# A change to a kernel

A Trainium2 kernel in Tile for eight cores. Each change is traced through the code before it is run; then its result is given, and at the end why.

## The inputs

From the reference program:

~~~python
kernel_name = 'mk_seq_postln_d1_jaxref_r4_962933'
~~~

The reference program's inputs, by name, type and shape, before any split over the cores:

~~~text
L0_attn_x: bfloat16 [1, 4096, 256]
L0_attn_Wqkv: bfloat16 [256, 768]
L0_attn_bqkv: bfloat16 [768]
L0_attn_gamma_q: bfloat16 [256]
L0_attn_beta_q: bfloat16 [256]
L0_attn_gamma_k: bfloat16 [256]
L0_attn_beta_k: bfloat16 [256]
L0_attn_Wo: bfloat16 [256, 256]
L0_attn_bo: bfloat16 [256]
L0_ffn_sg_w: bfloat16 [512, 256]
L0_ffn_su_w: bfloat16 [512, 256]
L0_ffn_sd_w: bfloat16 [256, 512]
L0_ffn_router_w: bfloat16 [8, 256]
L0_ffn_routing_bias: bfloat16 [8]
L0_ffn_wg: bfloat16 [8, 512, 256]
L0_ffn_wu: bfloat16 [8, 512, 256]
L0_ffn_wd: bfloat16 [8, 256, 512]
~~~

## The kernel

This version passes the check below.

~~~python
import ml_dtypes
import numpy as np
import concourse.bass as bass
import concourse.tile as tile
from concourse import mybir
from concourse.dve_ops import TENSOR_MUL_SAT
BF = mybir.dt.bfloat16
F32 = mybir.dt.float32
ACTF = mybir.ActivationFunctionType
OP = mybir.AluOpType
RANKS = ("core_a", "core_b", "hbm")
P = 128
NT = 4
H = 16
D = 16
G = D + 1
WSH = 384
WEX = 3072
def input_shard_spec():
    return {
        "L0_attn_x": (None, RANKS, None),
        "L0_ffn_sg_w": (RANKS, None),
        "L0_ffn_su_w": (RANKS, None),
        "L0_ffn_sd_w": (RANKS, None),
        "L0_ffn_wg": (RANKS, None, None),
        "L0_ffn_wu": (RANKS, None, None),
        "L0_ffn_wd": (RANKS, None, None),
    }
def _const_table():
    p = np.arange(P)[:, None]
    m = np.arange(P)[None, :]
    cols = {}
    cols["ident"] = (p == m)
    cols["causal"] = (p <= m)
    cols["strict"] = (p < m)
    cols["ones"] = np.ones((P, P))
    cols["fold"] = (p % 16 == m % 16)
    cols["row0"] = (p == 0) & (m >= 0)
    cols["block"] = np.repeat((p // 16 == np.arange(8)[None, :])[:, :, None], G, 2).reshape(P, 8 * G)
    offs, parts, at = {}, [], 0
    for k, v in cols.items():
        offs[k] = (at, v.shape[1])
        at += v.shape[1]
        parts.append(np.asarray(v, np.float32))
    return np.concatenate(parts, 1).astype(ml_dtypes.bfloat16), offs
def _rank_table():
    r = np.arange(8)[:, None, None]
    p = np.arange(P)[None, :, None]
    m = np.arange(P)[None, None, :]
    return ((p % 16 == m % 16) & (p // 16 < r)).astype(ml_dtypes.bfloat16).reshape(8 * P, P)
def kernel(tc: tile.TileContext, ins: dict, outs: list) -> None:
    nc = tc.nc
    out = outs[0]
    x = ins["L0_attn_x"]
    pid = nc.partition_id()
    tab, offs = _const_table()
    ctab = nc.inline_tensor(tab, name="ctab")
    rtab = nc.inline_tensor(_rank_table(), name="rtab")
    par = np.stack([(np.arange(P) // 16) % 2 == 0, (np.arange(P) // 16) % 2 == 1], 1).astype(np.float32)
    ptab = nc.inline_tensor(par, name="ptab")
    p = np.arange(P)[:, None]
    FH = mybir.dt.float16
    i8 = nc.inline_tensor(
        np.concatenate(
            [
                np.arange(8)[None, :] + 0 * p,
                512 * np.arange(8)[None, :] + 0 * p,
                p // 16 == np.arange(8)[None, :],
                2 * (np.arange(NT)[None, :] * P + p),
            ],
            1,
        ).astype(np.float32),
        name="i8",
    )
    io = nc.inline_tensor(
        np.concatenate([np.arange(P)[None, :] % 16 + 0 * p, np.arange(256)[None, :] + 0 * p], 1).astype(np.float16),
        name="io",
    )
    V, S, T, GP = nc.vector, nc.scalar, nc.tensor, nc.gpsimd
    import contextlib
    with contextlib.ExitStack() as st:
        cst = st.enter_context(tc.sbuf_pool(name="cst", bufs=1))
        wk = st.enter_context(tc.sbuf_pool(name="wk", bufs=2))
        psA = st.enter_context(tc.psum_pool(name="psA", bufs=4))
        psB = st.enter_context(tc.psum_pool(name="psB", bufs=4))
        def ct(shape, dt, name):
            return cst.tile(shape, dt, name=name)
        xs = ct([P, NT, 256], BF, "xs")
        wqkv = ct([P, 2, 768], BF, "wqkv")
        C = ct([P, tab.shape[1]], BF, "C")
        nc.sync.dma_start(out=xs[:], in_=x[0].rearrange("(b p) c -> p b c", p=P))
        nc.scalar.dma_start(out=C[:], in_=ctab[:, :])
        nc.sync.dma_start(out=wqkv[:], in_=ins["L0_attn_Wqkv"][:, :].rearrange("(h p) n -> p h n", p=P))
        pq = ct([P, 2], F32, "parq")
        nc.scalar.dma_start(out=pq[:], in_=ptab[:, :])
        bq = ct([P, 768], BF, "bq")
        V.memset(bq[:], 0.0)
        nc.scalar.dma_start(out=bq[0:1, :], in_=ins["L0_attn_bqkv"][:].unsqueeze(0))
        gq = ct([P, 4, 2], BF, "gq")
        for i, n in enumerate(["gamma_q", "beta_q"]):
            nc.scalar.dma_start(
                out=gq[:, i, :],
                in_=ins["L0_attn_" + n][:].rearrange("(h p) -> p h", p=P),
                allow_slow_non_contiguous=True,
            )
        gk = ct([P, 2, 256], BF, "gk")
        for i, n in enumerate(["gamma_k", "beta_k"]):
            nc.scalar.dma_start(out=gk[:, i, :], in_=ins["L0_attn_" + n][:].partition_broadcast(P))
        wgn = ct([P, 4, 256], BF, "wgn")
        wun = ct([P, 4, 256], BF, "wun")
        wdn = ct([P, 2, 512], BF, "wdn")
        nc.sync.dma_start(out=wgn[:], in_=ins["L0_ffn_wg"][0].rearrange("(b p) c -> p b c", p=P))
        nc.sync.dma_start(out=wun[:], in_=ins["L0_ffn_wu"][0].rearrange("(b p) c -> p b c", p=P))
        nc.sync.dma_start(out=wdn[:], in_=ins["L0_ffn_wd"][0].rearrange("(b p) c -> p b c", p=P))
        sgu = ct([P, 256], BF, "sgu")
        nc.sync.dma_start(out=sgu[0:64, :], in_=ins["L0_ffn_sg_w"][:, :])
        nc.sync.dma_start(out=sgu[64:128, :], in_=ins["L0_ffn_su_w"][:, :])
        sdn = ct([32, 512], BF, "sdn")
        nc.sync.dma_start(out=sdn[:], in_=ins["L0_ffn_sd_w"][:, :])
        wo = ct([P, 2, 256], BF, "wo")
        nc.sync.dma_start(out=wo[:], in_=ins["L0_attn_Wo"][:, :].rearrange("(h p) n -> p h n", p=P))
        bo = ct([P, 256], BF, "bo")
        V.memset(bo[:], 0.0)
        nc.sync.dma_start(out=bo[0:1, :], in_=ins["L0_attn_bo"][:].unsqueeze(0))
        rwn = ct([8, 256], BF, "rwn")
        nc.sync.dma_start(out=rwn[:], in_=ins["L0_ffn_router_w"][:, :])
        rbb = ct([P, 8], BF, "rbb")
        nc.sync.dma_start(out=rbb[:], in_=ins["L0_ffn_routing_bias"][:].partition_broadcast(P))
        rm = ct([P, P], BF, "rm")
        nc.sync.dma_start(out=rm[:], in_=rtab[bass.ds(pid * P, P), :])
        i8s = ct([P, 28], F32, "i8s")
        nc.sync.dma_start(out=i8s[:], in_=i8[:, :])
        iota8, e512, blk8, tok = i8s[:, 0:8], i8s[:, 8:16], i8s[:, 16:24], i8s[:, 24:28]
        ios = ct([P, 384], FH, "ios")
        nc.sync.dma_start(out=ios[:], in_=io[:, :])
        iom, ioc = ios[:, 0:P], ios[:, P:384]
        def cc_(k):
            a, n = offs[k]
            return C[:, a : a + n]
        ident = cc_("ident")
        s16 = ct([16, 2 * 8 * G], BF, "s16")
        sall = ct([P, 2 * 8 * G], BF, "sall")
        wmine = ct([P, WEX + WSH], BF, "wmine")
        wall = ct([P, 8, WEX + WSH], BF, "wall")
        ymine = ct([P, NT, 256], BF, "ymine")
        yall = ct([P, 8, NT, 256], BF, "yall")
        cc = st.enter_context(
            tc.collective(
                replica_groups=[list(range(8))],
                shared_outs=[sall[:], wall[:], yall[:]],
                sems=3,
            )
        )
        sem_s, sem_w, sem_y = cc.sems
        yT = ct([P, 4096, 2], BF, "yT")
        GP.memset(yT[:], 0.0)
        xT = ct([P, 2, 512], BF, "xT")
        for hf in range(2):
            tp = psB.tile([P, 512], BF, name="tp", tag="b")
            for tb in range(NT):
                T.transpose(tp[:, tb * P : (tb + 1) * P], xs[:, tb, hf * P : (hf + 1) * P], ident)
            if hf == 0:
                V.tensor_copy(xT[:, hf, :], tp[:])
            else:
                S.copy(xT[:, hf, :], tp[:])
        vaug = ct([P, NT, H, G], BF, "vaug")
        V.memset(vaug[:], 1.0)
        qn = ct([P, NT, 256], BF, "qn")
        kn = ct([P, NT, 256], BF, "kn")
        for tb in range(NT):
            ts = slice(tb * P, (tb + 1) * P)
            qk = psA.tile([P, 512], F32, name="qk", tag="a")
            T.matmul(qk[:], cc_("row0"), bq[:, 0:512], start=True, stop=False)
            T.matmul(qk[:], xT[:, 0, ts], wqkv[:, 0, 0:512], start=False, stop=False)
            T.matmul(qk[:], xT[:, 1, ts], wqkv[:, 1, 0:512], start=False, stop=True)
            vp = psB.tile([P, 256], F32, name="vp", tag="b")
            T.matmul(vp[:], cc_("row0"), bq[:, 512:768], start=True, stop=False)
            T.matmul(vp[:], xT[:, 0, ts], wqkv[:, 0, 512:768], start=False, stop=False)
            T.matmul(vp[:], xT[:, 1, ts], wqkv[:, 1, 512:768], start=False, stop=True)
            S.copy(vaug[:, tb, :, 0:D], vp[:].rearrange("p (h g) -> p h g", h=H))
            bs = wk.tile([P, 2, 6], F32, name="bs")
            mv = wk.tile([P, 2, 2], F32, name="mv")
            for i in range(2):
                V.bn_stats(bs[:, i, :], qk[:, i * 256 : (i + 1) * 256])
                V.bn_aggr(mv[:, i, :], bs[:, i, :])
            rs = wk.tile([P, 2], F32, name="rs")
            S.activation(rs[:], mv[:, :, 1], ACTF.Sqrt, scale=256.0 / 255.0)
            V.tensor_scalar(rs[:], rs[:], 1e-6, None, OP.add)
            V.reciprocal(rs[:], rs[:])
            nm = wk.tile([P, 2], F32, name="nm")
            V.scalar_tensor_tensor(nm[:], mv[:, :, 0], -1.0, rs[:], OP.mult, OP.mult)
            S.activation(qn[:, tb, :], qk[:, 0:256], ACTF.Identity, bias=nm[:, 0:1], scale=rs[:, 0:1])
            V.tensor_scalar(kn[:, tb, :], qk[:, 256:512], mv[:, 1, 0:1], rs[:, 1:2], OP.subtract, OP.mult)
            V.tensor_tensor(kn[:, tb, :], kn[:, tb, :], gk[:, 0, :], OP.mult)
            V.tensor_tensor(kn[:, tb, :], kn[:, tb, :], gk[:, 1, :], OP.add)
            V.tensor_tensor(kn[:, tb, :], kn[:, tb, :], kn[:, tb, :], OP.mult)
        kvl = ct([P, NT, 2, 8 * G], BF, "kvl")
        kvp = [psA.tile([P, 8 * G], F32, name="kvp", tag="a") for _ in range(2)]
        for tb in range(NT):
            for hf in range(2):
                T.matmul(
                    kvp[hf][:],
                    kn[:, tb, hf * P : (hf + 1) * P],
                    vaug[:, tb, hf * 8 : hf * 8 + 8, :],
                    start=tb == 0,
                    stop=tb == NT - 1,
                    skip_group_check=True,
                )
                V.tensor_tensor(kvl[:, tb, hf, :], kvp[hf][:], cc_("block"), OP.mult)
        sp = psB.tile([P, 2 * 8 * G], F32, name="sp", tag="b")
        T.matmul(sp[:], cc_("fold"), kvl[:, NT - 1, :, :], start=True, stop=True)
        V.tensor_copy(s16[:], sp[0:16, :])
        inc = cc.remote_dma_broadcast_einops(sall[:], s16[:], remote_sem=sem_s, repeat="R f c -> S (R f) c")
        cc.wait_inc(sem_s, inc, acquire=[sall[:]])
        pieces = []
        for src, base in ((wgn, 0), (wun, 1024)):
            for hf in range(2):
                pieces.append((base + hf * 512, [(src[:, b, hf * P : (hf + 1) * P]) for b in range(4)]))
        for bb in range(2):
            pieces.append((2048 + bb * 512, [wdn[:, j, (2 * bb + i) * P : (2 * bb + i + 1) * P] for i in range(2) for j in range(2)]))
        pieces.append((WEX, [sgu[:, 0:P], sgu[:, P:256]]))
        for n, (base, srcs) in enumerate(pieces):
            tp = psB.tile([P, 512], BF, name="wtp", tag="b")
            for i, s in enumerate(srcs):
                T.transpose(tp[:, i * P : (i + 1) * P], s, ident)
            w = len(srcs) * P
            if n % 2 == 0:
                V.tensor_copy(wmine[:, base : base + w], tp[:, 0:w])
            else:
                S.copy(wmine[:, base : base + w], tp[:, 0:w])
        tp = psB.tile([P, 128], BF, name="wtp2", tag="b")
        for b in range(4):
            T.transpose(tp[:, b * 32 : (b + 1) * 32], sdn[:, b * P : (b + 1) * P], ident[0:32, 0:32])
        V.tensor_copy(wmine[:, WEX + 256 : WEX + 384], tp[:])
        inc = cc.remote_dma_broadcast_einops(wall[:], wmine[:], remote_sem=sem_w, repeat="R p f -> S p R f")
        cc.wait_inc(sem_w, inc, acquire=[wall[:]])
        ab = ct([P, 2, 2, 2], F32, "ab")
        for pr in range(2):
            for i in range(2):
                V.tensor_scalar(ab[:, pr, i, :], gq[:, i, :], pq[:, pr : pr + 1], None, OP.mult)
        qT = ct([P, 2, 2, 512], BF, "qT")
        kT = ct([P, 2, 512], BF, "kT")
        for hf in range(2):
            tp = psB.tile([P, 512], BF, name="tp", tag="b")
            for tb in range(NT):
                T.transpose(tp[:, tb * P : (tb + 1) * P], qn[:, tb, hf * P : (hf + 1) * P], ident)
            for pr in range(2):
                S.activation(
                    qT[:, pr, hf, :], tp[:], ACTF.Square, bias=ab[:, pr, 1, hf : hf + 1], scale=ab[:, pr, 0, hf : hf + 1]
                )
            tp = psB.tile([P, 512], BF, name="tp", tag="b")
            for tb in range(NT):
                T.transpose(tp[:, tb * P : (tb + 1) * P], kn[:, tb, hf * P : (hf + 1) * P], ident)
            V.tensor_copy(kT[:, hf, :], tp[:])
        ops = []
        causal4 = cc_("causal").unsqueeze(1).to_broadcast([P, 4, P])
        for tb in range(NT):
            ts = slice(tb * P, (tb + 1) * P)
            pT = wk.tile([P, H, P], BF, name="pT")
            for j in range(4):
                sc = psA.tile([P, 4, P], F32, name="sc", tag="a")
                rows = slice(32 * j, 32 * j + 32)
                for n in range(4):
                    hf, pr = n // 2, n % 2
                    T.matmul(sc[:, n, :], kT[rows, hf, ts], qT[rows, pr, hf, ts], start=True, stop=True)
                V.tensor_tensor(pT[:, 4 * j : 4 * j + 4, :], sc[:], causal4, OP.mult)
            o = psB.tile([P, H, G], F32, name="o", tag="b")
            ops.append(o)
            for n in range(H):
                j, hf, pr = n // 4, (n % 4) // 2, n % 2
                h = hf * 8 + 2 * j + pr
                T.matmul(o[:, h, :], pT[:, n, :], vaug[:, tb, h, :], start=n == 0, stop=False, skip_group_check=True)
            if tb > 0:
                for hf in range(2):
                    for pr in range(2):
                        T.matmul(
                            o[:, hf * 8 : hf * 8 + 8, :],
                            qT[:, pr, hf, ts],
                            kvl[:, tb - 1, hf, :],
                            start=False,
                            stop=False,
                            skip_group_check=True,
                        )
        rp = psA.tile([P, 2 * 8 * G], F32, name="rp", tag="a")
        T.matmul(rp[:], rm[:], sall[:], start=True, stop=True)
        kvr = ct([P, 2, 8 * G], BF, "kvr")
        for hf in range(2):
            V.tensor_tensor(kvr[:, hf, :], rp[:, hf * 8 * G : (hf + 1) * 8 * G], cc_("block"), OP.mult)
        tp = psB.tile([P, 16], BF, name="rtp", tag="b")
        for hf in range(2):
            T.transpose(tp[:, hf * 8 : hf * 8 + 8], rwn[:, hf * P : (hf + 1) * P], ident[0:8, 0:8])
        rwT = ct([P, 2, 8], BF, "rwT")
        V.tensor_copy(rwT[:], tp[:].rearrange("p (h e) -> p h e", h=2))
        eps = ct([P, 1], F32, "eps")
        V.memset(eps[:], 1e-5)
        x1 = ct([P, NT, 256], F32, "x1")
        hi = ct([P, 512, 2], BF, "hi")
        lo = ct([P, 2, 512], BF, "lo")
        def layernorm(dst, r, eng):
            bs = wk.tile([P, 6], F32, name="lbs")
            mv = wk.tile([P, 2], F32, name="lmv")
            V.bn_stats(bs[:], r)
            V.bn_aggr(mv[:], bs[:])
            rs = wk.tile([P, 1], F32, name="lrs")
            S.activation(rs[:], mv[:, 1:2], ACTF.Sqrt, bias=eps[:])
            V.reciprocal(rs[:], rs[:])
            V.tensor_scalar(dst, r, mv[:, 0:1], rs[:], OP.subtract, OP.mult)
        for tb in range(NT):
            ts = slice(tb * P, (tb + 1) * P)
            o = ops[tb]
            for hf in range(2):
                for pr in range(2):
                    T.matmul(
                        o[:, hf * 8 : hf * 8 + 8, :],
                        qT[:, pr, hf, ts],
                        kvr[:, hf, :],
                        start=False,
                        stop=hf == 1 and pr == 1,
                        skip_group_check=True,
                    )
            z = wk.tile([P, H], F32, name="z")
            V.tensor_scalar(z[:], o[:, :, D], 1e-6, None, OP.add)
            V.reciprocal(z[:], z[:])
            at = wk.tile([P, H, D], BF, name="at")
            V.tensor_tensor(at[:], o[:, :, 0:D], z[:].unsqueeze(2).to_broadcast([P, H, D]), OP.mult)
            tp = psA.tile([P, 256], BF, name="atp", tag="a")
            for hf in range(2):
                T.transpose(tp[:, hf * P : (hf + 1) * P], at[:, hf * 8 : hf * 8 + 8, :], ident)
            aT = wk.tile([P, 2, P], BF, name="aT")
            S.copy(aT[:], tp[:].rearrange("p (h t) -> p h t", h=2))
            pr_ = psA.tile([P, 256], F32, name="prj", tag="a")
            T.matmul(pr_[:], cc_("row0"), bo[:], start=True, stop=False)
            T.matmul(pr_[:], aT[:, 0, :], wo[:, 0, :], start=False, stop=False)
            T.matmul(pr_[:], aT[:, 1, :], wo[:, 1, :], start=False, stop=True)
            r = wk.tile([P, 256], F32, name="r")
            V.tensor_tensor(r[:], pr_[:], xs[:, tb, :], OP.add)
            layernorm(x1[:, tb, :], r[:], V)
            xh = wk.tile([P, 256], BF, name="xh")
            S.copy(xh[:], x1[:, tb, :])
            xl = wk.tile([P, 256], BF, name="xl")
            V.tensor_tensor(xl[:], x1[:, tb, :], xh[:], OP.subtract)
            for src, dst in ((xh, hi[:, ts, :].rearrange("p t h -> p h t")), (xl, lo[:, :, ts])):
                tp = psA.tile([P, 256], BF, name="xtp", tag="a")
                for hf in range(2):
                    T.transpose(tp[:, hf * P : (hf + 1) * P], src[:, hf * P : (hf + 1) * P], ident)
                S.copy(dst, tp[:].rearrange("p (h t) -> p h t", h=2))
        lg = psB.tile([P, NT, 8], F32, name="lg", tag="b")
        for tb in range(NT):
            ts = slice(tb * P, (tb + 1) * P)
            for n, (s, hf) in enumerate([(0, 0), (0, 1), (1, 0), (1, 1)]):
                lhs = hi[:, ts, hf] if s == 0 else lo[:, hf, ts]
                T.matmul(lg[:, tb, :], lhs, rwT[:, hf, :], start=n == 0, stop=n == 3)
        pb = ct([P, NT, 8], F32, "pb")
        V.tensor_tensor(pb[:], lg[:], rbb[:].unsqueeze(1).to_broadcast([P, NT, 8]), OP.add)
        S.activation(pb[:], pb[:], ACTF.Sigmoid)
        mx = ct([P, NT, 8], F32, "mx")
        mi = ct([P, NT, 8], mybir.dt.uint32, "mi")
        for tb in range(NT):
            V.max(mx[:, tb, :], pb[:, tb, :])
            V.max_index(mi[:, tb, :], mx[:, tb, :], pb[:, tb, :])
        mif = ct([P, 2, NT], F32, "mif")
        V.tensor_copy(mif[:], mi[:, :, 0:2].rearrange("p b c -> p c b"))
        oh = ct([P, 2, NT, 8], BF, "oh")
        V.tensor_tensor(
            oh[:],
            iota8.unsqueeze(1).unsqueeze(1).to_broadcast([P, 2, NT, 8]),
            mif[:].unsqueeze(3).to_broadcast([P, 2, NT, 8]),
            OP.is_equal,
        )
        ohs = ct([P, NT, 8], BF, "ohs")
        V.tensor_tensor(ohs[:], oh[:, 0], oh[:, 1], OP.add)
        rk = psB.tile([P, NT + 1, 8], F32, name="rk", tag="b")
        T.matmul(rk[:, 0:NT, :], cc_("strict"), ohs[:], start=True, stop=False, skip_group_check=True)
        for tb in range(NT):
            T.matmul(
                rk[:, tb + 1 :, :],
                cc_("ones"),
                ohs[:, tb, :].unsqueeze(1).to_broadcast([P, NT - tb, 8]),
                start=False,
                stop=tb == NT - 1,
                skip_group_check=True,
            )
        cnt = ct([1, 8], mybir.dt.int32, "cnt")
        V.tensor_scalar(cnt[:], rk[0:1, NT, :], 1.0, None, OP.max)
        R2 = ct([P, NT, 8], F32, "R2")
        V.tensor_tensor(R2[:], rk[:, 0:NT, :], e512.unsqueeze(1).to_broadcast([P, NT, 8]), OP.add)
        pt = ct([P, 2, NT, 8], F32, "pt")
        V.tensor_tensor(pt[:], oh[:], R2[:].unsqueeze(1).to_broadcast([P, 2, NT, 8]), OP.mult)
        pos = ct([P, 8], F32, "pos")
        V.tensor_reduce(pos[:], pt[:], axis=mybir.AxisListType.X, op=OP.add)
        fi = ct([P, 8], mybir.dt.int32, "fi")
        V.tensor_scalar(fi[:], pos[:], 1.0 / 16.0, -0.46875, OP.mult, OP.add)
        fl = ct([P, 8], F32, "fl")
        V.tensor_copy(fl[:], fi[:])
        md = ct([P, 8], F32, "md")
        V.scalar_tensor_tensor(md[:], fl[:], -16.0, pos[:], OP.mult, OP.add)
        FH = mybir.dt.float16
        A = ct([P, 8, P], FH, "A")
        B = ct([P, 8, 256], FH, "B")
        for i in range(8):
            GP.tensor_scalar(A[:, i, :], iom, md[:, i : i + 1], None, OP.is_equal)
            V.tensor_scalar(B[:, i, :], ioc, fl[:, i : i + 1], tok[:, i % NT : i % NT + 1], OP.is_equal, OP.mult)
        ip = psB.tile([P, 256], F32, name="ip", tag="b")
        for i in range(8):
            T.matmul(ip[:], A[:, i, :], B[:, i, :], start=i == 0, stop=i == 7)
        idx = ct([P, 256], mybir.dt.uint16, "idx")
        V.tensor_copy(idx[:], ip[:])
        dd = ct([P, 2, 8, 8], BF, "dd")
        m32 = ct([P, 2, 8], F32, "m32")
        V.tensor_scalar(m32[:, 0, :], fl[:], 32.0, None, OP.mult)
        V.tensor_scalar(m32[:, 1, :], md[:], 2.0, None, OP.mult)
        V.tensor_tensor(
            dd[:],
            blk8.unsqueeze(1).unsqueeze(1).to_broadcast([P, 2, 8, 8]),
            m32[:].unsqueeze(3).to_broadcast([P, 2, 8, 8]),
            OP.mult,
        )
        cp = psB.tile([P, 64], F32, name="cp", tag="b")
        for i in range(2):
            T.matmul(cp[:], cc_("fold"), dd[:, i], start=i == 0, stop=i == 1)
        cidx = ct([P, 64], mybir.dt.uint16, "cidx")
        V.tensor_copy(cidx[:], cp[:])
        sm = ct([P, NT], F32, "sm")
        V.tensor_tensor(sm[:], mx[:, :, 0], mx[:, :, 1], OP.add)
        V.reciprocal(sm[:], sm[:])
        w2 = ct([P, 2, NT], F32, "w2")
        V.tensor_tensor(
            w2[:], mx[:, :, 0:2].rearrange("p b c -> p c b"), sm[:].unsqueeze(1).to_broadcast([P, 2, NT]), OP.mult
        )
        dg = ct([P, 2, NT, P], BF, "dg")
        wB = ct([P, 2, 512, 2], BF, "wB")
        for c in range(2):
            for tb in range(NT):
                V.tensor_scalar(dg[:, c, tb, :], ident, w2[:, c, tb : tb + 1], None, OP.mult)
            wp = psB.tile([P, 512], F32, name="wp", tag="b")
            T.matmul(wp[:], cc_("ones"), dg[:, c], start=True, stop=True)
            S.copy(wB[:, c], wp[:].unsqueeze(2).to_broadcast([P, 512, 2]))
        regs = {}
        for eng, k in ((T, "pe"), (S, "act"), (V, "dve")):
            for e in range(8):
                n = eng.value_load(cnt[0:1, e : e + 1], min_val=1, max_val=512)
                r1, r2 = eng.shape_register(2 * e), eng.shape_register(2 * e + 1)
                eng.move_shape([r1, r2], [[(1, n)], [(2, n)]])
                regs[k, e] = (r1, r2)
        wsg = ct([P, 2, 2, 8, 64], BF, "wsg")
        for hf in range(2):
            for which in range(2):
                a = WEX + hf * P + which * 64
                V.tensor_copy(wsg[:, which, hf], wall[:, :, a : a + 64])
        racc = [psB.tile([P, 2, 256], F32, name="racc", tag="b") for _ in range(2)]
        hT = wk.tile([P, 4, 512], BF, name="hTs")
        for b in range(4):
            gu = []
            for which in range(2):
                ps = psA.tile([P, 512], F32, name="gu", tag="a")
                gu.append(ps)
                for hf in range(2):
                    T.matmul(ps[:], wsg[:, which, hf, 2 * b : 2 * b + 2, :], hi[:, :, hf], start=hf == 0, stop=hf == 1)
            sl = wk.tile([P, 512], BF, name="sl")
            S.activation(sl[:], gu[0][:], ACTF.Silu)
            V.tensor_tensor(hT[:, b, :], gu[1][:], sl[:], OP.mult)
        for tb in range(NT):
            ts = slice(tb * P, (tb + 1) * P)
            for b in range(4):
                rhs = wall[:, :, WEX + 256 + b * 32 : WEX + 288 + b * 32]
                T.matmul(
                    racc[tb // 2][:, tb % 2, :], hT[:, b, ts], rhs,
                    start=b == 0 and tb % 2 == 0, stop=False, skip_group_check=True,
                )
        for e in range(8):
            xe = wk.tile([P, 512, 2], BF, name="xe")
            GP.indirect_copy(xe[:], hi[:], idx[:, e * 32 : e * 32 + 32], True)
            p1, p2 = regs["pe", e]
            a1, a2 = regs["act", e]
            v1, v2 = regs["dve", e]
            hT = wk.tile([P, 4, 512], BF, name="hT")
            for b in range(4):
                gu = []
                for which in range(2):
                    ps = psA.tile([P, 512], F32, name="gu", tag="a")
                    gu.append(ps)
                    for hf in range(2):
                        a = which * 1024 + hf * 512 + b * P
                        T.matmul(
                            ps[:].shape_from_register(p1),
                            wall[:, e, a : a + P],
                            xe[:, :, hf].shape_from_register(p2),
                            start=hf == 0,
                            stop=hf == 1,
                        )
                sl = wk.tile([P, 512], BF, name="sl")
                S.activation(sl[:].shape_from_register(a1), gu[0][:].shape_from_register(a1), ACTF.Silu)
                V.custom_op(
                    TENSOR_MUL_SAT,
                    out=hT[:, b, :].shape_from_register(v1),
                    in0=gu[1][:].shape_from_register(v1),
                    in1=sl[:].shape_from_register(v1),
                    s0=3.3895e38,
                    s1=-3.3895e38,
                )
            for hf in range(2):
                y = psB.tile([P, 512], F32, name="y", tag="b")
                for b in range(4):
                    a = 2048 + b * 256 + hf * P
                    T.matmul(
                        y[:].shape_from_register(p1),
                        wall[:, e, a : a + P],
                        hT[:, b, :].shape_from_register(p1),
                        start=b == 0,
                        stop=b == 3,
                    )
                dst = yT[:, e * 512 : (e + 1) * 512, hf]
                if hf == 0:
                    S.activation(dst.shape_from_register(a2), y[:].shape_from_register(a1), ACTF.Copy)
                else:
                    V.tensor_copy(dst.shape_from_register(v2), y[:].shape_from_register(v1))
        for c in range(2):
            yg = wk.tile([P, 512, 2], BF, name="yg")
            GP.indirect_copy(yg[:], yT[:], cidx[:, c * 32 : c * 32 + 32], True)
            V.tensor_tensor(yg[:], yg[:], wB[:, c], OP.mult)
            for tb in range(NT):
                ts = slice(tb * P, (tb + 1) * P)
                for hf in range(2):
                    T.matmul(
                        racc[tb // 2][:, tb % 2, hf * P : (hf + 1) * P], yg[:, ts, hf], ident,
                        start=False, stop=c == 1 and hf == 1, skip_group_check=True,
                    )
        for tb in range(NT):
            V.tensor_tensor(x1[:, tb, :], racc[tb // 2][:, tb % 2, :], x1[:, tb, :], OP.add)
        for tb in range(NT):
            layernorm(ymine[:, tb, :], x1[:, tb, :], V)
        inc = cc.remote_dma_broadcast_einops(yall[:], ymine[:], remote_sem=sem_y, repeat="R p b c -> S p R b c")
        cc.wait_inc(sem_y, inc, acquire=[yall[:]])
        nc.sync.dma_start(out=out[0].rearrange("(r b p) c -> p r b c", r=8, p=P), in_=yall[:])
~~~

## The check

Each version is built for the chip and then run in the instruction-level simulator with its race detector on. The run must end, and the outputs must be finite and agree with the reference within bounds. A version can fail by a data race, a semaphore race, a deadlock, NaN or inf, wrong values, a read of memory that it has not written, or a refusal by the build. The simulator fills memory that was never written with NaN and refuses most reads of bytes that still belong to an earlier tile. Tile gives a tile its slot at its first write; tiles of one tag take their slots in the order in which the code first writes them, while other ready work may be reordered; a deadlock over slots is found when the kernel is built.

## Change 1, to the kernel above

~~~diff
--- before.py
+++ after.py
@@ -66,20 +66,21 @@
                 np.arange(8)[None, :] + 0 * p,
                 512 * np.arange(8)[None, :] + 0 * p,
                 p // 16 == np.arange(8)[None, :],
-                2 * (np.arange(NT)[None, :] * P + p),
+                np.arange(NT)[None, :] * P + p,
             ],
             1,
         ).astype(np.float32),
         name="i8",
     )
     io = nc.inline_tensor(
-        np.concatenate([np.arange(P)[None, :] % 16 + 0 * p, np.arange(256)[None, :] + 0 * p], 1).astype(np.float16),
+        np.concatenate([np.arange(P)[None, :] % 16 + 0 * p, np.arange(256)[None, :] + 0 * p, p % 16 == np.arange(P)[None, :] % 16], 1).astype(np.float16),
         name="io",
     )
     V, S, T, GP = nc.vector, nc.scalar, nc.tensor, nc.gpsimd
     import contextlib
     with contextlib.ExitStack() as st:
         cst = st.enter_context(tc.sbuf_pool(name="cst", bufs=1))
+        xep = st.enter_context(tc.sbuf_pool(name="xep", bufs=8))
         wk = st.enter_context(tc.sbuf_pool(name="wk", bufs=2))
         psA = st.enter_context(tc.psum_pool(name="psA", bufs=4))
         psB = st.enter_context(tc.psum_pool(name="psB", bufs=4))
@@ -131,9 +132,9 @@
         i8s = ct([P, 28], F32, "i8s")
         nc.sync.dma_start(out=i8s[:], in_=i8[:, :])
         iota8, e512, blk8, tok = i8s[:, 0:8], i8s[:, 8:16], i8s[:, 16:24], i8s[:, 24:28]
-        ios = ct([P, 384], FH, "ios")
+        ios = ct([P, 512], FH, "ios")
         nc.sync.dma_start(out=ios[:], in_=io[:, :])
-        iom, ioc = ios[:, 0:P], ios[:, P:384]
+        iom, ioc, ifold = ios[:, 0:P], ios[:, P:384], ios[:, 384:512]
         def cc_(k):
             a, n = offs[k]
             return C[:, a : a + n]
@@ -152,7 +153,7 @@
             )
         )
         sem_s, sem_w, sem_y = cc.sems
-        yT = ct([P, 4096, 2], BF, "yT")
+        yT = ct([P, 1536, 2], BF, "yT")
         GP.memset(yT[:], 0.0)
         xT = ct([P, 2, 512], BF, "xT")
         for hf in range(2):
@@ -369,19 +370,31 @@
         )
         ohs = ct([P, NT, 8], BF, "ohs")
         V.tensor_tensor(ohs[:], oh[:, 0], oh[:, 1], OP.add)
-        rk = psB.tile([P, NT + 1, 8], F32, name="rk", tag="b")
+        ogt = ct([P, 2, NT, 8], BF, "ogt")
+        V.tensor_tensor(
+            ogt[:],
+            iota8.unsqueeze(1).unsqueeze(1).to_broadcast([P, 2, NT, 8]),
+            mif[:].unsqueeze(3).to_broadcast([P, 2, NT, 8]),
+            OP.is_gt,
+        )
+        rk = psB.tile([P, NT + 2, 8], F32, name="rk", tag="b")
         T.matmul(rk[:, 0:NT, :], cc_("strict"), ohs[:], start=True, stop=False, skip_group_check=True)
         for tb in range(NT):
             T.matmul(
-                rk[:, tb + 1 :, :],
+                rk[:, tb + 1 : NT + 1, :],
                 cc_("ones"),
                 ohs[:, tb, :].unsqueeze(1).to_broadcast([P, NT - tb, 8]),
                 start=False,
-                stop=tb == NT - 1,
+                stop=False,
                 skip_group_check=True,
             )
-        cnt = ct([1, 8], mybir.dt.int32, "cnt")
-        V.tensor_scalar(cnt[:], rk[0:1, NT, :], 1.0, None, OP.max)
+        for i in range(8):
+            T.matmul(
+                rk[:, NT + 1, :], cc_("ones"), ogt[:, i // NT, i % NT, :], start=False, stop=i == 7, skip_group_check=True
+            )
+        cnt = ct([1, 16], mybir.dt.int32, "cnt")
+        V.tensor_scalar(cnt[:, 0:8], rk[0:1, NT, :], 1.0, None, OP.max)
+        V.tensor_copy(cnt[:, 8:16], rk[0:1, NT + 1, :])
         R2 = ct([P, NT, 8], F32, "R2")
         V.tensor_tensor(R2[:], rk[:, 0:NT, :], e512.unsqueeze(1).to_broadcast([P, NT, 8]), OP.add)
         pt = ct([P, 2, NT, 8], F32, "pt")
@@ -398,28 +411,30 @@
         A = ct([P, 8, P], FH, "A")
         B = ct([P, 8, 256], FH, "B")
         for i in range(8):
-            GP.tensor_scalar(A[:, i, :], iom, md[:, i : i + 1], None, OP.is_equal)
+            V.tensor_scalar(A[:, i, :], iom, md[:, i : i + 1], None, OP.is_equal)
             V.tensor_scalar(B[:, i, :], ioc, fl[:, i : i + 1], tok[:, i % NT : i % NT + 1], OP.is_equal, OP.mult)
         ip = psB.tile([P, 256], F32, name="ip", tag="b")
         for i in range(8):
             T.matmul(ip[:], A[:, i, :], B[:, i, :], start=i == 0, stop=i == 7)
-        idx = ct([P, 256], mybir.dt.uint16, "idx")
-        V.tensor_copy(idx[:], ip[:])
-        dd = ct([P, 2, 8, 8], BF, "dd")
-        m32 = ct([P, 2, 8], F32, "m32")
-        V.tensor_scalar(m32[:, 0, :], fl[:], 32.0, None, OP.mult)
-        V.tensor_scalar(m32[:, 1, :], md[:], 2.0, None, OP.mult)
+        idx = ct([P, 257], mybir.dt.uint16, "idx")
+        V.memset(idx[:], 0)
+        V.tensor_copy(idx[:, 0:256], ip[:])
+        off = ct([P, 8], F32, "off")
+        V.tensor_copy(off[:], rk[:, NT + 1, :])
+        R3 = ct([P, NT, 8], F32, "R3")
+        V.tensor_tensor(R3[:], rk[:, 0:NT, :], off[:].unsqueeze(1).to_broadcast([P, NT, 8]), OP.add)
+        V.tensor_tensor(pt[:], oh[:], R3[:].unsqueeze(1).to_broadcast([P, 2, NT, 8]), OP.mult)
+        pc = ct([P, 8], F32, "pc")
+        V.tensor_reduce(pc[:], pt[:], axis=mybir.AxisListType.X, op=OP.add)
+        dd = ct([P, 8, 8], FH, "dd")
         V.tensor_tensor(
-            dd[:],
-            blk8.unsqueeze(1).unsqueeze(1).to_broadcast([P, 2, 8, 8]),
-            m32[:].unsqueeze(3).to_broadcast([P, 2, 8, 8]),
-            OP.mult,
+            dd[:], blk8.unsqueeze(1).to_broadcast([P, 8, 8]), pc[:].unsqueeze(2).to_broadcast([P, 8, 8]), OP.mult
         )
         cp = psB.tile([P, 64], F32, name="cp", tag="b")
-        for i in range(2):
-            T.matmul(cp[:], cc_("fold"), dd[:, i], start=i == 0, stop=i == 1)
-        cidx = ct([P, 64], mybir.dt.uint16, "cidx")
-        V.tensor_copy(cidx[:], cp[:])
+        T.matmul(cp[:], ifold, dd[:], start=True, stop=True)
+        cidx = ct([P, 65], mybir.dt.uint16, "cidx")
+        V.memset(cidx[:], 0)
+        V.tensor_copy(cidx[:, 0:64], cp[:])
         sm = ct([P, NT], F32, "sm")
         V.tensor_tensor(sm[:], mx[:, :, 0], mx[:, :, 1], OP.add)
         V.reciprocal(sm[:], sm[:])
@@ -435,13 +450,16 @@
             wp = psB.tile([P, 512], F32, name="wp", tag="b")
             T.matmul(wp[:], cc_("ones"), dg[:, c], start=True, stop=True)
             S.copy(wB[:, c], wp[:].unsqueeze(2).to_broadcast([P, 512, 2]))
-        regs = {}
+        regs, offr = {}, {}
         for eng, k in ((T, "pe"), (S, "act"), (V, "dve")):
             for e in range(8):
                 n = eng.value_load(cnt[0:1, e : e + 1], min_val=1, max_val=512)
                 r1, r2 = eng.shape_register(2 * e), eng.shape_register(2 * e + 1)
                 eng.move_shape([r1, r2], [[(1, n)], [(2, n)]])
                 regs[k, e] = (r1, r2)
+            if k != "pe":
+                for e in range(8):
+                    offr[k, e] = eng.value_load(cnt[0:1, 8 + e : 9 + e], min_val=0, max_val=1024)
         wsg = ct([P, 2, 2, 8, 64], BF, "wsg")
         for hf in range(2):
             for which in range(2):
@@ -467,9 +485,16 @@
                     racc[tb // 2][:, tb % 2, :], hT[:, b, ts], rhs,
                     start=b == 0 and tb % 2 == 0, stop=False, skip_group_check=True,
                 )
-        for e in range(8):
-            xe = wk.tile([P, 512, 2], BF, name="xe")
-            GP.indirect_copy(xe[:], hi[:], idx[:, e * 32 : e * 32 + 32], True)
+        U32 = mybir.dt.uint32
+        hi32 = hi[:].rearrange("p t h -> p (t h)").bitcast(U32)
+        yT32 = yT[:, 0:1024, :].rearrange("p t h -> p (t h)").bitcast(U32)
+        def dispatch(e):
+            xe = xep.tile([P, 516, 2], BF, name="xe")
+            GP.indirect_copy(
+                xe[:].rearrange("p t h -> p (t h)").bitcast(U32), hi32, idx[:, e * 32 : e * 32 + 33], True
+            )
+            return xe
+        def up(e, xe):
             p1, p2 = regs["pe", e]
             a1, a2 = regs["act", e]
             v1, v2 = regs["dve", e]
@@ -484,7 +509,7 @@
                         T.matmul(
                             ps[:].shape_from_register(p1),
                             wall[:, e, a : a + P],
-                            xe[:, :, hf].shape_from_register(p2),
+                            xe[:, 0:512, hf].shape_from_register(p2),
                             start=hf == 0,
                             stop=hf == 1,
                         )
@@ -498,6 +523,9 @@
                     s0=3.3895e38,
                     s1=-3.3895e38,
                 )
+            return hT
+        def down(e, hT):
+            p1, p2 = regs["pe", e]
             for hf in range(2):
                 y = psB.tile([P, 512], F32, name="y", tag="b")
                 for b in range(4):
@@ -509,15 +537,24 @@
                         start=b == 0,
                         stop=b == 3,
                     )
-                dst = yT[:, e * 512 : (e + 1) * 512, hf]
                 if hf == 0:
-                    S.activation(dst.shape_from_register(a2), y[:].shape_from_register(a1), ACTF.Copy)
+                    S.copy(yT[:, bass.ds(offr["act", e], 512), hf], y[:])
                 else:
-                    V.tensor_copy(dst.shape_from_register(v2), y[:].shape_from_register(v1))
+                    V.tensor_copy(yT[:, bass.ds(offr["dve", e], 512), hf], y[:])
+        xes = [dispatch(e) for e in range(8)]
+        prev = None
+        for e in range(8):
+            h = up(e, xes[e])
+            if prev is not None:
+                down(e - 1, prev)
+            prev = h
+        down(7, prev)
         for c in range(2):
-            yg = wk.tile([P, 512, 2], BF, name="yg")
-            GP.indirect_copy(yg[:], yT[:], cidx[:, c * 32 : c * 32 + 32], True)
-            V.tensor_tensor(yg[:], yg[:], wB[:, c], OP.mult)
+            yg = wk.tile([P, 516, 2], BF, name="yg")
+            GP.indirect_copy(
+                yg[:].rearrange("p t h -> p (t h)").bitcast(U32), yT32, cidx[:, c * 32 : c * 32 + 33], True
+            )
+            V.tensor_tensor(yg[:, 0:512], yg[:, 0:512], wB[:, c], OP.mult)
             for tb in range(NT):
                 ts = slice(tb * P, (tb + 1) * P)
                 for hf in range(2):
~~~

### Trace

1. Hunk by hunk:
   - `i8`: the last four columns become token numbers, not doubled. `io` gains a 128-column fold matrix.
   - `xep` is a new SBUF pool with 8 buffers.
   - `ios` becomes [P,512]; `ifold` is its last 128 columns.
   - `yT` becomes [P,1536,2].
   - `ogt` is new; `rk` gains row NT+1; `cnt` becomes [1,16].
   - `A` moves from GpSimd to VectorE.
   - `idx` becomes [P,257]; `off`, `R3` and `pc` are new; `dd` is fp16 [P,8,8]; `cidx` becomes [P,65].
   - `offr` holds registers on ScalarE and VectorE.
   - `dispatch`, `up` and `down` replace the expert loop. `xe` and `yg` become 516 pairs, gathered as uint32.
   - The evacuation of `y` becomes full width at a register offset in `yT`.

2. Index tables. `io` has 128+256+128 = 512 columns, matching `ios`. Its boolean part becomes 0 or 1 in fp16, and the existing DMA writes `ifold` before any use. Token numbers reach 511, exact in fp16. For expert 3, rank 20: `pos` = 1556, `fl` = 97, `md` = 4, so `ip` places the token at column 97 = 3·32+1, residue 4. Unfilled slots give 0, a valid token. Index range 0..511 fits the 512 words of `hi32`.

3. Does the 33rd index column read unwritten bytes? 516 words need ceil(516/16) = 33 columns. For `e` = 0 the slice is 0:33, whose last column belongs to expert 1. For `e` = 7 it is 224:257, and column 256 holds 0 from `V.memset(idx[:], 0)`. The same memset closes it for `cidx`: the slices are 0:33 and 32:65. Words 512..515 are never read, since `xe[:, 0:512, hf]` and `yg[:, 0:512]` are the readers.

4. PSUM group in `rk`. It spans 6·8·4 = 192 bytes, one bank. The first matmul starts with 128 output partitions. By the Trainium skill's PSUM page this clears the written-bits over the whole bank in all written quadrants. The first `start=False` matmul onto row NT therefore overwrites at `tb` = 0. At `i` = 0 row NT+1 overwrites, and `i` = 1..7 add. The slice `rk[:, tb + 1 : NT + 1, :]` has 4,3,2,1 rows for tb = 0..3, equal to `NT - tb`. Row NT+1 is the number of assignments with expert below e, the exclusive offset.

5. Compact positions. `pc` = rank + `off`, at most 1023, exact in fp16. The old `pt` is read by `pos` before it is overwritten; Tile tracks that write after read. `dd[p,i,b]` = blk8[p,b]·pc[p,i], so `cp` at column i·8+b, partition m, receives `pc` of partition 16b + m%16. Column c·32 + t//16, residue t%16, is what the gather expects. `yT32` has 1024 words, so the range is respected. `R3` and `off` each take one PSUM input on VectorE, which is legal. `A` on VectorE reads SBUF fp16 with an fp32 scalar, also legal.

6. Slots and space. `xep` takes 8·2080 = 16640 bytes after padding; `yT` gives back 10240 and the old `xe` pair 4096. The other growth is under 1 KiB, so the rise is small. `xe` has eight writes in eight slots. `up(e)` writes the `hT` of e while that of e-1 lives, two slots. `down(e-1)` comes before `up(e+1)`, so the slot frees. In psB, two `racc` tiles stay live and two slots serve `y`; `y` for hf = 0 and 1 fill them and each is freed by its evacuation. `rk`, `ip`, `cp` and `wp` need at most four slots, with no reader of `rk` behind a later tile. No cycle appears.

7. Do overlapping writes into `yT` destroy results? Expert e writes [off_e, off_e+512), of which cnt_e columns count. The next expert begins at off_e+cnt_e and overwrites the tail, provided that order holds. Each half stays on one engine (ScalarE for hf 0, VectorE for hf 1), and Tile tracks the write after write. The largest end is 1024+512 = 1536, in bounds. An expert with zero tokens writes one spurious column at off_e, which its successor covers or which lies past 1023. The destination is sound.

8. What does the source of that copy hold? The matmul lines inside `down` are untouched: `y[:].shape_from_register(p1)` and `hT[:, b, :].shape_from_register(p1)`. Register `p1` carries n = max(count, 1). The new reads are `S.copy(yT[:, bass.ds(offr["act", e], 512), hf], y[:])` and the VectorE twin, both over all 512 columns. The removed lines read `y[:].shape_from_register(a1)` and `(v1)`, exactly n columns.

9. Numbers for that read. There are 512 tokens with two choices each, 1024 assignments over eight experts, so the mean n is 128. All eight cannot be 512, since the sum would be 4096. For n = 128 the four matmuls write columns 0..127 of the 2 KiB bank; columns 128..511, 1536 bytes per partition, receive nothing for this tile.

10. Could something else write those columns under this `y`? No memset of `y` exists. `start=b == 0` clears bits and not data by the PSUM page, so the old bytes stay. The slot previously held `wp` (512 fp32), another psB tile, or an earlier `y`, so columns n..511 belong to an earlier tile. The full-width copy reads them; the simulator refuses such a read. The fact that later experts overwrite the `yT` tail does not help, since the refusal falls on the source. This repeats for e = 0, a middle e = 4 and e = 7 whenever n < 512.

11. Remaining places. `up` still uses registers on its reads of `xe`, `gu` and `sl`, and the SwiGLU product reads only n columns. `hT` in `down` is read under `p1`, covered by the `v1` write of the same n. The `offr` loads read `cnt[0:1, 8+e]`, written by the added `V.tensor_copy`. `yT[:, 0:1024]` is filled by the initial memset and the experts. Nothing else fails.

12. Weighing. The routing arithmetic, slots and `yT` order hold. The fault is the full-width read of a partly written `y`, met at expert 0 on every schedule if its count is below 512, and certainly at some expert. The forecast is a refused read of another tile's PSUM bytes, before wrong values could appear. The remaining doubt is whether the ownership check sees the register-limited write as the whole tile.

Verdict before the run: it reads memory that it has not written, or goes out of bounds (chance of passing: 17 in 100).

### Result

The version read memory that it had not written, or went out of bounds.

~~~text
concourse.bass_interp.WorkerFailure: Worker process crashed during simulation: 1 (exit code 1), 2 (exit code 1), 3 (exit code 1), 4 (exit code 1), 5 (exit code 1), 6 (exit code 1), 7 (exit code 1), 8 (exit code 1)
Worker 1 raised RuntimeError: Attempt to read data for psum tensor y_1513 (id: 96) accessed memory that's potentially conflicting with
- wp_873 (line 450, id: 68)
(The other workers' errors are in this exception's `raised`, and on stderr.)
~~~

## Trying a fix

Steps 8 to 10 found this fault. The message names `y_1513` as the tile read and `wp_873` (id 68) as the earlier owner. The full-width copies need defined bytes past column n, so a memset of each `y` supplies them and keeps the change's register-offset copies.

~~~diff
--- before.py
+++ after.py
@@ -529,4 +529,5 @@
             for hf in range(2):
                 y = psB.tile([P, 512], F32, name="y", tag="b")
+                V.memset(y[:], 0.0)
                 for b in range(4):
                     a = 2048 + b * 256 + hf * P
~~~

The memset takes all 512 columns of the slot before `start=b == 0` overwrites the first n, so both copies read only bytes of this `y`, zeros past n. Slot counts and space are unchanged, and each memset waits only for an earlier `y` to be released. The remaining risk is a fault hidden so far: the overlapping register-offset writes into `yT` or its uint32 gather. Ordering looked sound, so passing is likely. Chance of passing: 83 in 100.

The patched version passed the check.

The run confirms that zeroing each `y` lets the version pass; the patched version was not run on a chip. The patch cures the undefined read, though no gathered value depends on the zeros. Each `y`'s matmuls now wait for a VectorE memset. The forecast's "each memset waits only for an earlier `y` to be released" is false: the first memsets reuse slots of other psB tiles.

## Why change 1 failed

The deciding rule is the check's own: most reads of bytes still recorded as an earlier tile's are refused, these copies' included, whatever becomes of the copied values. Before the change `a1` and `v1` protected these lines, carrying the same `n` as the matmuls' `p1`.

On a chip. The surplus probably does no harm (not run): each tail in `yT` is overwritten by the next expert on the same engine or lies at column 1024 or beyond, outside `yT32`.

The trace in hindsight. The forecast before change 1 was right, and steps 8 to 10 decided it.

Two side remarks are false, and neither touches the verdict. Step 6 says that no reader of `rk` stands behind a later tile, but `off` and `R3` read `rk` after the code has written `ip`; four slots hold both tiles, so nothing blocks. Step 7 says that an expert with zero tokens writes one spurious column, but it is its matmuls that stop at one: the full-width copy writes 512, all of which later experts' copies cover or which lie at column 1024 or beyond.

Step 12's doubt, whether a register-limited write counts as the whole tile, is settled: it does not. Step 10 left the previous owner open, and the message settled it.

To carry over. When an evacuation changes from a register-limited shape to a full tile, check that every column it reads has been written in that tile, even if the surplus output is later overwritten.
